# A change to a kernel

A Trainium2 kernel in raw Bass. Each change is traced through the code before it is run; then its result is given, and at the end why.

## The inputs

The reference program's inputs, by name, type and shape:

~~~text
dense_ctx: float32 [2048, 16]
ids: int32 [2048, 32]
tbl_0: float32 [1000, 128]
tbl_1: float32 [12500, 128]
tbl_2: float32 [1000, 128]
tbl_3: float32 [1000, 128]
tbl_4: float32 [1250, 128]
tbl_5: float32 [12500, 128]
tbl_6: float32 [125000, 128]
tbl_7: float32 [1000, 128]
tbl_8: float32 [1250, 128]
tbl_9: float32 [12500, 128]
tbl_10: float32 [1000, 128]
tbl_11: float32 [1000, 128]
tbl_12: float32 [1250, 128]
tbl_13: float32 [1000, 128]
tbl_14: float32 [12500, 128]
tbl_15: float32 [12500, 128]
tbl_16: float32 [1000, 128]
tbl_17: float32 [1000, 128]
tbl_18: float32 [12500, 128]
tbl_19: float32 [1000, 128]
tbl_20: float32 [1000, 128]
tbl_21: float32 [1000, 128]
tbl_22: float32 [1000, 128]
tbl_23: float32 [1000, 128]
tbl_24: float32 [1000, 128]
tbl_25: float32 [12500, 128]
tbl_26: float32 [12500, 128]
tbl_27: float32 [12500, 128]
tbl_28: float32 [1000, 128]
tbl_29: float32 [1000, 128]
tbl_30: float32 [1000, 128]
tbl_31: float32 [1000, 128]
W_top1: float32 [512, 512]
b_top1: float32 [512]
W_top2: float32 [512, 256]
b_top2: float32 [256]
W_top3: float32 [256, 1]
~~~

## The kernel

This version passes the check below.

~~~python
from contextlib import ExitStack
import concourse.bass as bass
from concourse import mybir
F32 = mybir.dt.float32
F32R = mybir.dt.float32r
I32 = mybir.dt.int32
ALU = mybir.AluOpType
ACT = mybir.ActivationFunctionType
P = 128
N_FEAT = 32
N_DENSE = 16
HALF = N_FEAT // 2
N_SEL = 12
SEL_ROWS = 1000
SEL_K = 8
SEL_P = SEL_ROWS // SEL_K
SEL_P16 = SEL_P // 16 * 16
K_HALF = SEL_K // 2
N_GATH = N_FEAT - N_SEL
CHUNK = 4
CHUNKS = [(c, min(CHUNK, N_GATH - c)) for c in range(0, N_GATH, CHUNK)]
NC = len(CHUNKS)
PAIR = 2 * P
Q = P // 4
UNITS = N_SEL // 2
UNIT_SLOTS = 2
HALF_SLOTS = 3
RAW_SLOTS = 4
def feature_slots(shapes):
    small = [f for f in range(N_FEAT) if shapes[f][0] == SEL_ROWS]
    selected = small[:N_SEL]
    return selected, [f for f in range(N_FEAT) if f not in selected]
def weight_rows(slots):
    def pair(a, b):
        i, j = sorted((slots[a], slots[b]))
        return i * N_FEAT - i * (i + 1) // 2 + j - i - 1
    n_pairs = N_FEAT * (N_FEAT - 1) // 2
    rows = []
    for g in range(HALF):
        for f in range(N_FEAT):
            h = f - HALF
            if f < HALF:
                rows.append(pair(f, g + HALF))
            elif h < g:
                rows.append(pair(f, g + HALF))
            elif h > g:
                rows.append(pair(g, h))
            else:
                rows.append(n_pairs + g)
    return rows
def dlrm_tower(nc, dense, ids, ids_selected, tables_selected, tables_gathered,
               w1, b1, w2, b2, w3, identity, row_numbers, upper_mask, out):
    n_samples = ids.shape[0]
    n_tiles = n_samples // P
    n_pairs = n_tiles // 2
    last = n_pairs - 1
    h1_n, h2_n = w2.shape
    K1, K2, K3 = w1.shape[0] // P, h1_n // P, h2_n // P
    assert n_pairs >= 3 and (K1, K2, K3) == (4, 4, 2) and NC == 5 and UNITS == 6 and n_pairs >= 4
    with ExitStack() as ctx:
        def sb(name, shape, dt=F32):
            return ctx.enter_context(nc.sbuf_tensor(name, shape, dt))
        def psum(name, shape, dt=F32):
            return ctx.enter_context(nc.psum_tensor(name, shape, dt))
        def sem(name):
            return ctx.enter_context(nc.semaphore(name))
        rows_T = sb("rows_T", [P, 2, P, N_FEAT])
        table_hi = sb("table_hi", [P, N_SEL, SEL_K, P], F32R)
        table_lo = sb("table_lo", [P, N_SEL, SEL_K, P], F32R)
        gathered = sb("gathered", [P, 2, N_GATH, P])
        onehot = sb("onehot", [P, HALF_SLOTS, K_HALF, 2, PAIR], F32R)
        id_rows = sb("id_rows", [P, UNIT_SLOTS, 2, PAIR], I32)
        tile_ids = sb("tile_ids", [P, n_tiles, N_GATH], I32)
        dense_sb = sb("dense_sb", [P, n_tiles, N_DENSE])
        ident = sb("ident", [P, P])
        row_no = sb("row_no", [P, SEL_K])
        mask = sb("mask", [P, HALF, HALF], I32)
        pairs = sb("pairs", [P, 2, N_FEAT, N_FEAT])
        w1_sb = sb("w1_sb", [P, K1, h1_n])
        w2_sb = sb("w2_sb", [P, K2, h2_n])
        vectors = sb("vectors", [P, K2 + 2 * K3])
        b1_sb, b2_sb, w3_sb = vectors[:, 0:K2], vectors[:, K2:K2 + K3], vectors[:, K2 + K3:]
        x0 = sb("x0", [P, K1, PAIR])
        x1 = sb("x1", [P, K2, PAIR])
        x2 = x0[:, 0:K3, :]
        y_sb = x1[:, 0, 0:2 * Q].rearrange("p (t s) -> p t s", t=2)
        raw_slots = [pairs[:, 0, :, :].rearrange("p g f -> p (g f)"),
                     pairs[:, 1, :, :].rearrange("p g f -> p (g f)"),
                     x0[:, :, :].rearrange("p k s -> p (k s)"),
                     x1[:, :, :].rearrange("p k s -> p (k s)")]
        def raw(f):
            return raw_slots[f % RAW_SLOTS]
        sel_ps = psum("sel_ps", [P, 2, 2, PAIR])
        gram_ps = psum("gram_ps", [P, 4 * 16 * N_FEAT])
        work_ps = psum("work_ps", [P, 2, CHUNK, P])
        chunk_bank = [0, 1, 1, 0, 0, 1, 0, 1, 0, 1]
        pairs_bank = [0, 1]
        def layer_ps(bank, n):
            return work_ps[:, bank, 2 * n:2 * n + 2, :].rearrange("p a s -> p (a s)")
        def doubles():
            return gram_ps[:, :].rearrange("p (s a g) -> p s a g", a=2, g=N_FEAT)
        def singles():
            return gram_ps[:, 0:P * N_FEAT // 4].rearrange("p (s g) -> p s g", g=N_FEAT)
        row_no_in = sem("row_no_in")
        ident_in = sem("ident_in")
        consts_in = sem("consts_in")
        weights_in = sem("weights_in")
        table_in = [sem(f"table_in{f}") for f in range(N_SEL)]
        id_row_in = [sem(f"id_row_in{s}") for s in range(UNIT_SLOTS)]
        first_ids_in = sem("first_ids_in")
        tile_ids_in = sem("tile_ids_in")
        chunk_in = [[sem(f"chunk_in{b}_{c}") for c in range(NC)] for b in range(2)]
        hi_ready = sem("hi_ready")
        table_ready = sem("table_ready")
        onehot_ready = sem("onehot_ready")
        onehot_used = sem("onehot_used")
        sel_moved = sem("sel_moved")
        chunk_turned = sem("chunk_turned")
        chunk_moved = sem("chunk_moved")
        gram_done = sem("gram_done")
        gram_read = sem("gram_read")
        pairs_merged = sem("pairs_merged")
        pairs_ready = sem("pairs_ready")
        x0_done = sem("x0_done")
        x0_ready = sem("x0_ready")
        x1_done = sem("x1_done")
        x1_ready = sem("x1_ready")
        x2_done = sem("x2_done")
        x2_ready = sem("x2_ready")
        y_done = sem("y_done")
        y_ready = sem("y_ready")
        out_stored = sem("out_stored")
        def at(i, o, per_pair, more=0):
            return i * per_pair + (o * per_pair + more)
        def out_rows(first):
            return out[:, bass.ds(first, PAIR)].rearrange("o (t q s) -> (o q) t s", t=2, q=4)
        def known_first(i, o):
            return isinstance(i, int) and i + o == 0
        block = ctx.enter_context(nc.Block())
        @block.sync
        def _(sp):
            def load_id_rows(i, o, u):
                slot = u % UNIT_SLOTS
                if u >= UNIT_SLOTS:
                    sp.wait_ge(onehot_ready, at(i, o, 2 * UNITS, 2 * (u - UNIT_SLOTS + 1)))
                elif not known_first(i, o):
                    sp.wait_ge(onehot_ready, at(i, o - 1, 2 * UNITS, 2 * (u + UNITS - UNIT_SLOTS + 1)))
                rows = ids_selected[2 * u:2 * u + 2, bass.ds(at(i, o, PAIR), PAIR)]
                sp.dma_start(id_rows[:, slot, :, :], rows.unsqueeze(0).broadcast_to([P, 2, PAIR])
                             ).then_inc(id_row_in[slot], 16)
            def load_table(f):
                if f >= RAW_SLOTS:
                    sp.wait_ge(table_ready, f - RAW_SLOTS + 1)
                sp.dma_start(raw(f)[0:SEL_P16, :], tables_selected[f, 0:SEL_P16, :]).then_inc(table_in[f], 16)
                sp.dma_start(raw(f)[SEL_P16:SEL_P, :], tables_selected[f, SEL_P16:SEL_P, :]
                             ).then_inc(table_in[f], 16)
            sp.dma_start(row_no[:, :], row_numbers).then_inc(row_no_in, 16)
            load_id_rows(0, 0, 0)
            load_table(0)
            load_table(1)
            load_id_rows(0, 0, 1)
            load_table(2)
            sp.dma_start(ident[:, :], identity).then_inc(ident_in, 16)
            load_table(3)
            for u in range(2, UNITS):
                load_table(2 * u)
                load_id_rows(0, 0, u)
                load_table(2 * u + 1)
            sp.dma_start(mask[:, :, :], upper_mask).then_inc(consts_in, 16)
            for q in range(4):
                sp.dma_start(dense_sb[32 * q:32 * q + 32, :, :],
                             dense.rearrange("(t s q) k -> q s t k", s=P // 4, q=4)[q]).then_inc(consts_in, 16)
            for src, dst in ((w1.rearrange("(k p) n -> p k n", p=P), w1_sb[:, :, :]),
                             (w2.rearrange("(k p) n -> p k n", p=P), w2_sb[:, :, :]),
                             (w3, w3_sb[:, :]), (b1, b1_sb[:, :]), (b2, b2_sb[:, :])):
                sp.dma_start(dst, src).then_inc(weights_in, 16)
            with sp.Fori(0, n_pairs - 1) as i:
                for u in range(UNITS):
                    load_id_rows(i, 1, u)
            sp.wait_ge(out_stored, n_pairs * 16)
        @block.gpsimd
        def _(pool):
            for p in range(n_pairs):
                for t in range(2):
                    if p == 0 and t == 0:
                        pool.wait_ge(first_ids_in, 16)
                    elif p == 0:
                        pool.wait_ge(tile_ids_in, 16)
                    for c, (first, n) in enumerate(CHUNKS):
                        if p > 0:
                            pool.wait_ge(chunk_turned, 2 * NC * (p - 1) + NC * t + c + 1)
                        pool.nop(nofuse=True)
                        for g in range(first, first + n):
                            slot_id = tile_ids[:, 2 * p + t, g:g + 1]
                            nc.gpsimd.indirect_dma_start(
                                gathered[:, t, g, :], None, tables_gathered[g],
                                bass.IndirectOffsetOnAxis(ap=slot_id, axis=0)).then_inc(chunk_in[t][c], 16)
        @block.tensor
        def _(pe):
            def turn(i, o, cc, bank=None):
                t, c = divmod(cc, NC)
                first, n = CHUNKS[c]
                pe.wait_ge(chunk_in[t][c], at(i, o, 16 * n, 16 * n))
                first_pair = known_first(i, o)
                if bank is not None:
                    pe.wait_ge(chunk_moved, at(i, o, 2 * NC, cc))
                elif cc == 1 and not first_pair:
                    pe.wait_ge(sel_moved, at(i, o, UNITS, 2))
                elif cc in (3, 5) and not first_pair:
                    pe.wait_ge(x0_ready, at(i, o - 1, 2, 1 if cc == 3 else 2))
                elif cc in (6, 7) and not first_pair:
                    pe.wait_ge(x1_ready, at(i, o - 1, 2, cc - 5))
                elif cc >= 2:
                    earlier = max(b for b in range(cc) if chunk_bank[b] == chunk_bank[cc])
                    pe.wait_ge(chunk_moved, at(i, o, 2 * NC, earlier + 1))
                for g in range(n):
                    last_op = nc.tensor.transpose(work_ps[:, chunk_bank[cc] if bank is None else bank, g, :], gathered[:, t, first + g, :],
                                                  ident[:, :])
                last_op.then_inc(chunk_turned, 1)
            def select(i, o, u):
                for h in range(2):
                    pe.wait_ge(onehot_ready, at(i, o, 2 * UNITS, 2 * u + h + 1))
                    if h == 0 and u >= 2:
                        pe.wait_ge(sel_moved, at(i, o, UNITS, u - 1))
                    elif h == 0 and not known_first(i, o):
                        pe.wait_ge(sel_moved, at(i, o - 1, UNITS, UNITS + u - 1))
                    for e in range(2):
                        for kk in range(K_HALF):
                            k = h * K_HALF + kk
                            for part in (table_hi, table_lo):
                                last_op = nc.tensor.matmul(sel_ps[:, u % 2, e, :], part[0:SEL_P, 2 * u + e, k, :],
                                                           onehot[0:SEL_P, (2 * u + h) % HALF_SLOTS, kk, e, :],
                                                           start=(e == 0 and k == 0 and part is table_hi),
                                                           stop=(e == 1 and k == SEL_K - 1 and part is table_lo))
                    last_op.then_inc(onehot_used, 1)
            def gram_waits(i, o, t):
                pe.wait_ge(chunk_moved, at(i, o, 2 * NC, NC * (t + 1)))
                pe.wait_ge(sel_moved, at(i, o, UNITS, UNITS))
                if not (known_first(i, o) and t == 0):
                    pe.wait_ge(gram_read, at(i, o, 2, t))
            def gram_doubles(t):
                for s in range(P // 4):
                    for j in range(2):
                        rows = rows_T[:, t, 4 * s + 2 * j:4 * s + 2 * j + 2, :].rearrange("p a g -> p (a g)")
                        last_op = nc.tensor.matmul(gram_ps[64 * j:64 * j + 64, 64 * s:64 * s + 64], rows, rows,
                                                   start=True, stop=True)
                last_op.then_inc(gram_done, 1)
            def gram_singles(t):
                for s in range(P // 4):
                    for j in range(4):
                        rows = rows_T[:, t, 4 * s + j, :]
                        last_op = nc.tensor.matmul(singles()[32 * j:32 * j + 32, s, :], rows, rows,
                                                   start=True, stop=True)
                last_op.then_inc(gram_done, 1)
            def turn_pairs(i, o, t, bank):
                pe.wait_ge(pairs_ready, at(i, o, 2, t + 1))
                for k in range(K1):
                    g = HALF + k * (P // N_FEAT)
                    last_op = nc.tensor.transpose(
                        work_ps[:, bank, k, :],
                        pairs[:, t, g:g + P // N_FEAT, :].rearrange("p g f -> p (g f)"), ident[:, :])
                last_op.then_inc(x0_done, 1)
            def layer3(i, o, bank=1):
                pe.wait_ge(x2_ready, at(i, o, 1, 1))
                for k in range(K3):
                    samples = x2[:, k, :].rearrange("p (t q s) -> p q t s", t=2, q=4)
                    for q in range(4):
                        last_op = nc.tensor.matmul(
                            work_ps[32 * q:32 * q + 32, bank, 0, 0:2 * Q].rearrange("p (t s) -> p t s", t=2),
                            w3_sb[:, k:k + 1].to_broadcast([P, 32]), samples[:, q, :, :],
                            start=(k == 0), stop=(k == K3 - 1))
                last_op.then_inc(y_done, 1)
            def layer1(i, o, m):
                for n in range(2):
                    for k in range(K1):
                        first = (2 * m + n) * P
                        last_op = nc.tensor.matmul(layer_ps(m, n), w1_sb[:, k, first:first + P],
                                                   x0[:, k, :], start=(k == 0), stop=(k == K1 - 1))
                last_op.then_inc(x1_done, 1)
            def layer2(i, o):
                pe.wait_ge(x1_ready, at(i, o, 2, 2))
                for n in range(K3):
                    for k in range(K2):
                        last_op = nc.tensor.matmul(layer_ps(0, n), w2_sb[:, k, n * P:(n + 1) * P],
                                                   x1[:, k, :], start=(k == 0), stop=(k == K2 - 1))
                last_op.then_inc(x2_done, 1)
            def to_first_gram(i, o):
                turn(i, o, 0)
                select(i, o, 2)
                turn(i, o, 1)
                pe.wait_ge(chunk_moved, at(i, o, 2 * NC, 1))
                turn_pairs(i, o - 1, 0, pairs_bank[0])
                select(i, o, 3)
                turn(i, o, 2)
                turn(i, o, 3)
                select(i, o, 4)
                pe.wait_ge(chunk_moved, at(i, o, 2 * NC, 3))
                turn_pairs(i, o - 1, 1, pairs_bank[1])
                turn(i, o, 4)
                select(i, o, 5)
                turn(i, o, 5)
                for m in range(2):
                    pe.wait_ge(chunk_moved, at(i, o, 2 * NC, 5 + m))
                    layer1(i, o - 1, m)
                gram_waits(i, o, 0)
                gram_doubles(0)
                turn(i, o, 6)
                turn(i, o, 7)
            for u in range(UNITS):
                pe.wait_ge(table_ready, 2 * u + 2)
                select(0, 0, u)
                if u == 1:
                    pe.wait_ge(ident_in, 16)
                for cc in ((), (0,), (1, 2), (3, 4), (5,), (6, 7))[u]:
                    turn(0, 0, cc)
            gram_waits(0, 0, 0)
            gram_doubles(0)
            select(0, 1, 0)
            turn(0, 0, 8)
            turn(0, 0, 9)
            select(0, 1, 1)
            gram_waits(0, 0, 1)
            gram_singles(1)
            pe.wait_ge(weights_in, 80)
            with pe.Fori(0, n_pairs - 2) as i:
                to_first_gram(i, 1)
                select(i, 2, 0)
                turn(i, 1, 8)
                turn(i, 1, 9)
                select(i, 2, 1)
                pe.wait_ge(chunk_moved, at(i, 1, 2 * NC, 9))
                layer2(i, 0)
                gram_waits(i, 1, 1)
                gram_singles(1)
                layer3(i, 0)
            def layer1_tile(t):
                pe.wait_ge(x0_ready, 2 * last + t + 1)
                for n in range(K2):
                    for k in range(K1):
                        last_op = nc.tensor.matmul(work_ps[:, 1 - t, n, :], w1_sb[:, k, n * P:(n + 1) * P],
                                                   x0[:, k, t * P:(t + 1) * P],
                                                   start=(k == 0), stop=(k == K1 - 1))
                last_op.then_inc(x1_done, 1)
            def layer2_tile(t):
                pe.wait_ge(x1_ready, 2 * last + t + 1)
                for n in range(K3):
                    for k in range(K2):
                        last_op = nc.tensor.matmul(work_ps[:, 1 - t, n, :], w2_sb[:, k, n * P:(n + 1) * P],
                                                   x1[:, k, t * P:(t + 1) * P],
                                                   start=(k == 0), stop=(k == K2 - 1))
                last_op.then_inc(x2_done, 1)
            def layer3_tile(t):
                pe.wait_ge(x2_ready, last + t + 1)
                for k in range(K3):
                    for q in range(4):
                        first = t * P + q * Q
                        last_op = nc.tensor.matmul(work_ps[32 * q:32 * q + 32, 1 - t, K3, 0:Q],
                                                   w3_sb[:, k:k + 1].to_broadcast([P, 32]),
                                                   x2[:, k, first:first + Q],
                                                   start=(k == 0), stop=(k == K3 - 1))
                last_op.then_inc(y_done, 1)
            to_first_gram(0, last)
            pe.wait_ge(chunk_moved, 2 * NC * last + 7)
            layer2(0, last - 1)
            turn(0, last, 8, 1)
            layer3(0, last - 1, 0)
            turn(0, last, 9, 1)
            pe.wait_ge(y_ready, last)
            turn_pairs(0, last, 0, 0)
            gram_waits(0, last, 1)
            gram_singles(1)
            layer1_tile(0)
            turn_pairs(0, last, 1, 0)
            layer1_tile(1)
            layer2_tile(0)
            layer2_tile(1)
            layer3_tile(0)
            layer3_tile(1)
        @block.scalar
        def _(act):
            def move_chunk(i, o, cc, bank=None):
                t, c = divmod(cc, NC)
                first, n = CHUNKS[c]
                act.wait_ge(chunk_turned, at(i, o, 2 * NC, cc + 1))
                nc.scalar.activation(
                    rows_T[:, t, :, N_SEL + first:N_SEL + first + n],
                    work_ps[:, chunk_bank[cc] if bank is None else bank, 0:n, :].rearrange("p f s -> p s f"), ACT.Copy).then_inc(chunk_moved, 1)
            def move_unit(i, o, u):
                if u == 0 and not known_first(i, o):
                    act.wait_ge(gram_done, at(i, o, 2))
                act.wait_ge(onehot_used, at(i, o, 2 * UNITS, 2 * u + 2))
                nc.scalar.activation(rows_T[:, :, :, 2 * u:2 * u + 2].rearrange("p t s e -> p (t s) e"),
                                     sel_ps[:, u % 2, :, :].rearrange("p e s -> p s e"), ACT.Copy
                                     ).then_inc(sel_moved, 1)
            def move_x0(i, o, t, bank):
                act.wait_ge(x0_done, at(i, o, 2, t + 1))
                nc.scalar.activation(
                    x0[:, :, t * P:(t + 1) * P].rearrange("p k (s q) -> p k q s", q=4),
                    work_ps[:, bank, :, :].rearrange("p k (q s) -> p k q s", q=4), ACT.Copy).then_inc(x0_ready, 1)
            def move_x1(i, o, m):
                act.wait_ge(x1_done, at(i, o, 2, m + 1))
                if m == 0 and not known_first(i, o):
                    act.wait_ge(out_stored, at(i, o, 16))
                for n in range(2 * m, 2 * m + 2):
                    last_op = nc.scalar.activation(x1[:, n, :], layer_ps(m, n % 2), ACT.Relu,
                                                   bias=b1_sb[:, n:n + 1])
                last_op.then_inc(x1_ready, 1)
            def move_x2(i, o):
                act.wait_ge(x2_done, at(i, o, 1, 1))
                for n in range(K3):
                    last_op = nc.scalar.activation(x2[:, n, :], layer_ps(0, n), ACT.Relu,
                                                   bias=b2_sb[:, n:n + 1])
                last_op.then_inc(x2_ready, 1)
            def move_y(i, o, bank=1):
                act.wait_ge(y_done, at(i, o, 1, 1))
                nc.scalar.activation(y_sb, work_ps[:, bank, 0, 0:2 * Q].rearrange("p (t s) -> p t s", t=2),
                                     ACT.Copy).then_inc(y_ready, 1)
                act.wait_ge(y_ready, at(i, o, 1, 1))
                act.dma_start(out_rows(at(i, o, PAIR)), y_sb[0:P:32, :, :]).then_inc(out_stored, 16)
            def to_first_gram(i, o):
                move_chunk(i, o, 0)
                move_unit(i, o, 2)
                move_chunk(i, o, 1)
                move_x0(i, o - 1, 0, pairs_bank[0])
                move_unit(i, o, 3)
                move_chunk(i, o, 2)
                move_chunk(i, o, 3)
                move_unit(i, o, 4)
                move_x0(i, o - 1, 1, pairs_bank[1])
                move_chunk(i, o, 4)
                move_unit(i, o, 5)
                move_chunk(i, o, 5)
                move_x1(i, o - 1, 0)
                move_x1(i, o - 1, 1)
            def step_and_next(i, o):
                to_first_gram(i, o)
                for cc in range(6, 2 * NC):
                    move_chunk(i, o, cc)
                move_x2(i, o - 1)
                move_unit(i, o + 1, 0)
                move_y(i, o - 1)
                move_unit(i, o + 1, 1)
            act.dma_start(tile_ids[:, 0, :], ids[0:P, :]).then_inc(first_ids_in, 16)
            act.dma_start(tile_ids[:, 1:, :], ids[P:, :].rearrange("(t p) g -> p t g", p=P)
                          ).then_inc(tile_ids_in, 16)
            def split_table(f):
                act.wait_ge(table_in[f], 32)
                nc.scalar.activation(table_hi[0:SEL_P, f, :, :].rearrange("p k d -> p (k d)"),
                                     raw(f)[0:SEL_P, :], ACT.Copy).then_inc(hi_ready, 1)
            split_table(0)
            split_table(1)
            for u in range(UNITS):
                if u + 1 < UNITS:
                    split_table(2 * u + 2)
                    split_table(2 * u + 3)
                move_unit(0, 0, u)
                for cc in ((), (0,), (1, 2), (3, 4), (5,), (6, 7))[u]:
                    move_chunk(0, 0, cc)
            move_chunk(0, 0, 8)
            move_chunk(0, 0, 9)
            move_unit(0, 1, 0)
            move_unit(0, 1, 1)
            act.wait_ge(weights_in, 80)
            step_and_next(0, 1)
            with act.Fori(0, n_pairs - 3) as i:
                step_and_next(i, 2)
            to_first_gram(0, last)
            move_chunk(0, last, 6)
            move_chunk(0, last, 7)
            move_x2(0, last - 1)
            move_chunk(0, last, 8, 1)
            move_y(0, last - 1, 0)
            move_chunk(0, last, 9, 1)
            def move_x1_tile(t):
                act.wait_ge(x1_done, 2 * last + t + 1)
                if t == 0:
                    act.wait_ge(out_stored, 16 * last)
                for n in range(K2):
                    last_op = nc.scalar.activation(x1[:, n, t * P:(t + 1) * P], work_ps[:, 1 - t, n, :],
                                                   ACT.Relu, bias=b1_sb[:, n:n + 1])
                last_op.then_inc(x1_ready, 1)
            def move_x2_tile(t):
                act.wait_ge(x2_done, last + t + 1)
                for n in range(K3):
                    last_op = nc.scalar.activation(x2[:, n, t * P:(t + 1) * P], work_ps[:, 1 - t, n, :],
                                                   ACT.Relu, bias=b2_sb[:, n:n + 1])
                last_op.then_inc(x2_ready, 1)
            def move_y_tile(t):
                act.wait_ge(y_done, last + t + 1)
                nc.scalar.activation(y_sb[:, t, :], work_ps[:, 1 - t, K3, 0:Q], ACT.Copy).then_inc(y_ready, 1)
            move_x0(0, last, 0, 0)
            move_x0(0, last, 1, 0)
            move_x1_tile(0)
            move_x1_tile(1)
            move_x2_tile(0)
            move_x2_tile(1)
            move_y_tile(0)
            move_y_tile(1)
            act.wait_ge(y_ready, last + 2)
            act.dma_start(out_rows(last * PAIR), y_sb[0:P:32, :, :]).then_inc(out_stored, 16)
        @block.vector
        def _(dve):
            def compare(i, o, u, halves=(0, 1)):
                slot = u % UNIT_SLOTS
                dve.wait_ge(id_row_in[slot], at(i, o, 16 * UNITS // UNIT_SLOTS, 16 * (u // UNIT_SLOTS + 1)))
                for h in halves:
                    if not (known_first(i, o) and 2 * u + h < HALF_SLOTS):
                        dve.wait_ge(onehot_used, at(i, o, 2 * UNITS, 2 * u + h - HALF_SLOTS + 1))
                    for kk in range(K_HALF):
                        k = h * K_HALF + kk
                        for e in range(2):
                            last_op = nc.vector.tensor_scalar(onehot[:, (2 * u + h) % HALF_SLOTS, kk, e, :],
                                                              id_rows[:, slot, e, :], row_no[:, k:k + 1], None,
                                                              ALU.is_equal)
                    last_op.then_inc(onehot_ready, 1)
            def turn_doubles(i, o, q):
                if q == 0:
                    dve.wait_ge(gram_done, at(i, o, 2, 1))
                quadrant = slice(32 * q, 32 * q + 32)
                last_op = nc.vector.transpose(pairs[quadrant, 0, :, :],
                                              doubles()[quadrant, :, q % 2, :].rearrange("p s g -> p g s"))
                if q == 3:
                    last_op.then_inc(gram_read, 1)
            def turn_singles(i, o):
                dve.wait_ge(gram_done, at(i, o, 2, 2))
                nc.vector.transpose(pairs[:, 1, :, :], singles().rearrange("p s g -> p g s")
                                    ).then_inc(gram_read, 1)
            def merge_pairs(i, o, t):
                dve.wait_ge(gram_read, at(i, o, 2, t + 1))
                dve.nop(nofuse=True)
                nc.vector.copy_predicated(pairs[:, t, HALF:, HALF:], mask[:, :, :], pairs[:, t, 0:HALF, 0:HALF]
                                          ).then_inc(pairs_merged, 1)
                dve.wait_ge(pairs_merged, at(i, o, 2, t + 1))
                diagonal = pairs[:, t, HALF:, :].rearrange("p g f -> p (g f)")[:, HALF::N_FEAT + 1]
                nc.vector.tensor_copy(diagonal, dense_sb[:, bass.ds(at(i, o, 2, t), 1), :].rearrange(
                    "p t k -> p (t k)")).then_inc(pairs_ready, 1)
            def split_table(f):
                dve.wait_ge(hi_ready, f + 1)
                nc.vector.tensor_tensor(table_lo[0:SEL_P, f, :, :].rearrange("p k d -> p (k d)"),
                                        raw(f)[0:SEL_P, :],
                                        table_hi[0:SEL_P, f, :, :].rearrange("p k d -> p (k d)").bitcast(F32),
                                        ALU.subtract).then_inc(table_ready, 1)
            def to_first_gram(i, o):
                turn_singles(i, o - 1)
                compare(i, o, 3, (1,))
                merge_pairs(i, o - 1, 1)
                compare(i, o, 4)
                compare(i, o, 5)
            def gram0_and_next(i, o):
                compare(i, o + 1, 0)
                compare(i, o + 1, 1, (0,))
                for q in range(4):
                    turn_doubles(i, o, q)
                compare(i, o + 1, 1, (1,))
                merge_pairs(i, o, 0)
                compare(i, o + 1, 2)
                compare(i, o + 1, 3, (0,))
            dve.wait_ge(row_no_in, 16)
            compare(0, 0, 0)
            split_table(0)
            split_table(1)
            compare(0, 0, 1, (0,))
            split_table(2)
            compare(0, 0, 1, (1,))
            split_table(3)
            for u in range(2, UNITS):
                compare(0, 0, u, (0,))
                split_table(2 * u)
                split_table(2 * u + 1)
                compare(0, 0, u, (1,))
            dve.wait_ge(consts_in, 80)
            gram0_and_next(0, 0)
            with dve.Fori(0, n_pairs - 2) as i:
                to_first_gram(i, 1)
                gram0_and_next(i, 1)
            to_first_gram(0, last)
            for q in range(4):
                turn_doubles(0, last, q)
            merge_pairs(0, last, 0)
            turn_singles(0, last)
            merge_pairs(0, last, 1)
def kernel(**inputs):
    import numpy as np
    import concourse.bacc as bacc
    from concourse.bass_utils import run_bass_kernel_spmd
    tables = [np.asarray(inputs[f"tbl_{f}"]) for f in range(N_FEAT)]
    selected, gathered = feature_slots([t.shape for t in tables])
    ids = np.asarray(inputs["ids"])
    arrays = {
        "dense": np.asarray(inputs["dense_ctx"]),
        "ids": ids[:, gathered],
        "ids_selected": ids[:, selected].T,
        "tables_selected": np.stack([tables[f].reshape(SEL_P, SEL_K * P) for f in selected]),
        **{f"table_{f}": tables[f] for f in gathered},
        "w1": np.asarray(inputs["W_top1"])[weight_rows(selected + gathered)],
        "b1": np.asarray(inputs["b_top1"]).reshape(-1, P).T,
        "w2": np.asarray(inputs["W_top2"]),
        "b2": np.asarray(inputs["b_top2"]).reshape(-1, P).T,
        "w3": np.asarray(inputs["W_top3"]).reshape(-1, P).T,
        "identity": np.eye(P, dtype=np.float32),
        "row_numbers": np.arange(P * SEL_K, dtype=np.float32).reshape(P, SEL_K),
        "upper_mask": np.tile(np.triu(np.ones((HALF, HALF), np.int32), 1), (P, 1, 1)),
    }
    arrays = {name: np.ascontiguousarray(a) for name, a in arrays.items()}
    nc = bacc.Bacc("TRN2", target_bir_lowering=False, num_devices=1)
    dram = {name: nc.dram_tensor(name, a.shape, mybir.dt.from_np(a.dtype), kind="ExternalInput").ap()
            for name, a in arrays.items()}
    n_samples = ids.shape[0]
    out = nc.dram_tensor("out", (1, n_samples), F32, kind="ExternalOutput").ap()
    dlrm_tower(nc, dram["dense"], dram["ids"], dram["ids_selected"], dram["tables_selected"],
               [dram[f"table_{f}"] for f in gathered], dram["w1"], dram["b1"], dram["w2"], dram["b2"],
               dram["w3"], dram["identity"], dram["row_numbers"], dram["upper_mask"], out)
    result = run_bass_kernel_spmd(nc, [arrays], core_ids=[0])
    return result.results[0]["out"].reshape(n_samples, 1)
~~~

## The check

Each version is built for the chip and then run in the instruction-level simulator with its race detector on. The run must end, and the outputs must be finite and agree with the reference within bounds. A version can fail by a data race, a semaphore race, a deadlock, NaN or inf, wrong values, a read of memory that it has not written, or a refusal by the build. The simulator fills memory that was never written with NaN and refuses most reads of bytes that still belong to an earlier tile. The race detector takes semaphore waits and drains, with what follows from them, as order. Queue order serves between TensorE's matmuls and transposes, except in the row-tile case below; on another engine it does not order a compute instruction's write after an earlier compute instruction's read, whatever the distance. It also counts as data races, when nothing orders them, two engines on one PSUM bank and 32-partition quadrant, reads included; two matmuls from different row tiles of one tiling mode into one bank and quadrant; and two Pool instructions in which different Q7 cores both read or both write the same 16 partitions, the cores being counted from each operand's start partition. A wait on an engine's compute instruction covers its earlier compute instructions. Most reads of SBUF or PSUM bytes last written under another tensor's name are refused, padding included.

## Change 1, to the kernel above

~~~diff
--- before.py
+++ after.py
@@ -26,6 +26,7 @@
 UNIT_SLOTS = 2
 HALF_SLOTS = 3
 RAW_SLOTS = 4
+SPLIT_K = 2
 def feature_slots(shapes):
     small = [f for f in range(N_FEAT) if shapes[f][0] == SEL_ROWS]
     selected = small[:N_SEL]
@@ -130,6 +131,9 @@
         y_done = sem("y_done")
         y_ready = sem("y_ready")
         out_stored = sem("out_stored")
+        x0_half_ready = sem("x0_half_ready")
+        x1_half_ready = sem("x1_half_ready")
+        x2_half_ready = sem("x2_half_ready")
         def at(i, o, per_pair, more=0):
             return i * per_pair + (o * per_pair + more)
         def out_rows(first):
@@ -170,13 +174,17 @@
             for q in range(4):
                 sp.dma_start(dense_sb[32 * q:32 * q + 32, :, :],
                              dense.rearrange("(t s q) k -> q s t k", s=P // 4, q=4)[q]).then_inc(consts_in, 16)
+            load_id_rows(0, 1, 0)
+            load_id_rows(0, 1, 1)
             for src, dst in ((w1.rearrange("(k p) n -> p k n", p=P), w1_sb[:, :, :]),
                              (w2.rearrange("(k p) n -> p k n", p=P), w2_sb[:, :, :]),
                              (w3, w3_sb[:, :]), (b1, b1_sb[:, :]), (b2, b2_sb[:, :])):
                 sp.dma_start(dst, src).then_inc(weights_in, 16)
-            with sp.Fori(0, n_pairs - 1) as i:
+            for u in range(2, UNITS):
+                load_id_rows(0, 1, u)
+            with sp.Fori(0, n_pairs - 2) as i:
                 for u in range(UNITS):
-                    load_id_rows(i, 1, u)
+                    load_id_rows(i, 2, u)
             sp.wait_ge(out_stored, n_pairs * 16)
         @block.gpsimd
         def _(pool):
@@ -335,6 +343,8 @@
                 layer3(i, 0)
             def layer1_tile(t):
                 pe.wait_ge(x0_ready, 2 * last + t + 1)
+                if t == 1:
+                    pe.wait_ge(x0_half_ready, 1)
                 for n in range(K2):
                     for k in range(K1):
                         last_op = nc.tensor.matmul(work_ps[:, 1 - t, n, :], w1_sb[:, k, n * P:(n + 1) * P],
@@ -343,6 +353,8 @@
                 last_op.then_inc(x1_done, 1)
             def layer2_tile(t):
                 pe.wait_ge(x1_ready, 2 * last + t + 1)
+                if t == 1:
+                    pe.wait_ge(x1_half_ready, 1)
                 for n in range(K3):
                     for k in range(K2):
                         last_op = nc.tensor.matmul(work_ps[:, 1 - t, n, :], w2_sb[:, k, n * P:(n + 1) * P],
@@ -351,6 +363,8 @@
                 last_op.then_inc(x2_done, 1)
             def layer3_tile(t):
                 pe.wait_ge(x2_ready, last + t + 1)
+                if t == 1:
+                    pe.wait_ge(x2_half_ready, 1)
                 for k in range(K3):
                     for q in range(4):
                         first = t * P + q * Q
@@ -471,17 +485,23 @@
             move_chunk(0, last, 8, 1)
             move_y(0, last - 1, 0)
             move_chunk(0, last, 9, 1)
+            def move_x0_half():
+                act.wait_ge(x0_done, 2 * last + 2)
+                nc.scalar.activation(
+                    x0[:, 0:K1 // 2, P:].rearrange("p k (s q) -> p k q s", q=4),
+                    work_ps[:, 0, 0:K1 // 2, :].rearrange("p k (q s) -> p k q s", q=4), ACT.Copy
+                    ).then_inc(x0_ready, 1)
             def move_x1_tile(t):
                 act.wait_ge(x1_done, 2 * last + t + 1)
                 if t == 0:
                     act.wait_ge(out_stored, 16 * last)
-                for n in range(K2):
+                for n in range(K2 if t == 0 else K2 // 2):
                     last_op = nc.scalar.activation(x1[:, n, t * P:(t + 1) * P], work_ps[:, 1 - t, n, :],
                                                    ACT.Relu, bias=b1_sb[:, n:n + 1])
                 last_op.then_inc(x1_ready, 1)
             def move_x2_tile(t):
                 act.wait_ge(x2_done, last + t + 1)
-                for n in range(K3):
+                for n in range(K3 if t == 0 else K3 // 2):
                     last_op = nc.scalar.activation(x2[:, n, t * P:(t + 1) * P], work_ps[:, 1 - t, n, :],
                                                    ACT.Relu, bias=b2_sb[:, n:n + 1])
                 last_op.then_inc(x2_ready, 1)
@@ -489,7 +509,7 @@
                 act.wait_ge(y_done, last + t + 1)
                 nc.scalar.activation(y_sb[:, t, :], work_ps[:, 1 - t, K3, 0:Q], ACT.Copy).then_inc(y_ready, 1)
             move_x0(0, last, 0, 0)
-            move_x0(0, last, 1, 0)
+            move_x0_half()
             move_x1_tile(0)
             move_x1_tile(1)
             move_x2_tile(0)
@@ -536,10 +556,14 @@
                     "p t k -> p (t k)")).then_inc(pairs_ready, 1)
             def split_table(f):
                 dve.wait_ge(hi_ready, f + 1)
-                nc.vector.tensor_tensor(table_lo[0:SEL_P, f, :, :].rearrange("p k d -> p (k d)"),
-                                        raw(f)[0:SEL_P, :],
-                                        table_hi[0:SEL_P, f, :, :].rearrange("p k d -> p (k d)").bitcast(F32),
-                                        ALU.subtract).then_inc(table_ready, 1)
+                raw_f = raw(f).rearrange("p (k d) -> p k d", d=P)
+                for k in range(0, SEL_K, SPLIT_K):
+                    last_op = nc.vector.tensor_tensor(
+                        table_lo[0:SEL_P, f, k:k + SPLIT_K, :].rearrange("p k d -> p (k d)"),
+                        raw_f[0:SEL_P, k:k + SPLIT_K, :].rearrange("p k d -> p (k d)"),
+                        table_hi[0:SEL_P, f, k:k + SPLIT_K, :].rearrange("p k d -> p (k d)").bitcast(F32),
+                        ALU.subtract)
+                last_op.then_inc(table_ready, 1)
             def to_first_gram(i, o):
                 turn_singles(i, o - 1)
                 compare(i, o, 3, (1,))
@@ -550,8 +574,11 @@
                 compare(i, o + 1, 0)
                 compare(i, o + 1, 1, (0,))
                 for q in range(4):
+                    if q == 2 and known_first(i, o):
+                        compare(i, o + 1, 1, (1,))
                     turn_doubles(i, o, q)
-                compare(i, o + 1, 1, (1,))
+                if not known_first(i, o):
+                    compare(i, o + 1, 1, (1,))
                 merge_pairs(i, o, 0)
                 compare(i, o + 1, 2)
                 compare(i, o + 1, 3, (0,))
@@ -579,6 +606,20 @@
             merge_pairs(0, last, 0)
             turn_singles(0, last)
             merge_pairs(0, last, 1)
+            dve.wait_ge(x0_done, 2 * last + 2)
+            nc.vector.tensor_copy(x0[:, K1 // 2:, P:].rearrange("p k (s q) -> p k q s", q=4),
+                                  work_ps[:, 0, K1 // 2:, :].rearrange("p k (q s) -> p k q s", q=4)
+                                  ).then_inc(x0_half_ready, 1)
+            dve.wait_ge(x1_done, 2 * last + 2)
+            for n in range(K2 // 2, K2):
+                last_op = nc.vector.tensor_scalar(x1[:, n, P:], work_ps[:, 0, n, :], b1_sb[:, n:n + 1], 0.0,
+                                                  ALU.add, ALU.max)
+            last_op.then_inc(x1_half_ready, 1)
+            dve.wait_ge(x2_done, last + 2)
+            for n in range(K3 // 2, K3):
+                last_op = nc.vector.tensor_scalar(x2[:, n, P:], work_ps[:, 0, n, :], b2_sb[:, n:n + 1], 0.0,
+                                                  ALU.add, ALU.max)
+            last_op.then_inc(x2_half_ready, 1)
 def kernel(**inputs):
     import numpy as np
     import concourse.bacc as bacc
~~~

### Trace

1. The hunks in order.
- `SPLIT_K = 2`: new constant.
- Three new semaphores: `x0_half_ready`, `x1_half_ready`, `x2_half_ready`.
- SP: `load_id_rows(0, 1, 0)` and `(0, 1, 1)` move ahead of the weight loads; pair 1's units 2..5 are unrolled; the loop becomes `n_pairs - 2` trips with o = 2. Touches `id_rows`, `id_row_in`, `onehot_ready`.
- PE tail: `layer1_tile(1)`, `layer2_tile(1)`, `layer3_tile(1)` each wait on one new semaphore for 1.
- ACT tail: `move_x0_half` copies `work_ps[:, 0, 0:2, :]` into `x0[:, 0:2, P:]`; `move_x1_tile(1)` covers n = 0, 1; `move_x2_tile(1)` covers n = 0.
- DVE `split_table`: one `tensor_tensor` becomes four, k = 0, 2, 4, 6; `table_ready` on the last.
- DVE `gram0_and_next`: for the first pair, `compare(0, 1, 1, (1,))` moves between `turn_doubles` q = 1 and q = 2.
- DVE tail: reads `work_ps[:, 0, 2:, :]` into `x0`, then `work_ps[:, 0, 2:4]` into `x1`, then `work_ps[:, 0, 1]` into `x2`.

2. SP reordering. Are the loads the same set? Before: pairs 1..n_pairs−1 through i + 1. After: pair 1 unrolled, then i + 2 for i = 0..n_pairs−3, which is pairs 2..n_pairs−1. The wait values are unchanged, since `at` depends on i + o only.
Can the weights, now behind two waits, be held for ever? `load_id_rows(0, 1, 0)` waits `onehot_ready >= 2*(0+6-2+1) = 10`, and u = 1 waits for 12. These are pair 0's compares. They need `onehot_used` up to 9 from PE's prologue selects, which need `table_ready` and `sel_moved`; all of these come before `pe.wait_ge(weights_in, 80)` and `act.wait_ge(weights_in, 80)`. The table loads are issued earlier on SP. The five weight DMAs go out after 12 is reached, so no cycle forms.
`load_id_rows(0, 1, 2)` waits `onehot_ready >= 12 + 2 = 14`, which DVE's `compare(0, 1, 0)` supplies without weights.

3. `split_table` on DVE. `raw(f)` is [128, 1024]; with d = 128 it is [128, 8, 128]. Each piece is 2 × 128 = 256 elements on partitions 0..124, and the four pieces cover k = 0..7 disjointly in `table_lo`. All follow `dve.wait_ge(hi_ready, f + 1)`. The increment sits on the last piece, and a wait on an engine's compute instruction covers its earlier compute instructions, so SP's `wait_ge(table_ready, f - RAW_SLOTS + 1)` and PE's `wait_ge(table_ready, 2 * u + 2)` still cover all four. Both SBUF inputs start at partition 0. The count stays one per table.

4. The moved compare. `compare(0, 1, 1, (1,))` waits `id_row_in[1] >= 48 + 16 = 64` and `onehot_used >= 12 + 3 - 3 + 1 = 13`. Value 13 comes from h = 0 of `select(0, 1, 0)`, which PE issues straight after `gram_doubles(0)`. That select waits `onehot_ready >= 13` (DVE's earlier `compare(0, 1, 0)`) and `sel_moved >= 5`. It does not wait on `gram_read`, so delaying q = 2 and q = 3 behind this compare closes no loop. The order of `onehot_ready` increments is unchanged: 13, 14, 15, 16. It writes `onehot` slot 3 % 3 = 0, last read by the matmuls that give `onehot_used` 13, which is the wait it holds. In the loop, i is a register and o = 1, so `known_first` is false and the old order stands.

5. PSUM layout. `work_ps` is [128, 2, 4, 128] fp32. One index of the second dimension is 4 × 128 × 4 = 2048 bytes, one bank. `sel_ps` takes 2 × 2 × 256 × 4 = 4096 bytes, `gram_ps` 2048 × 4 = 8192, `work_ps` 4096; the total is 16384, all eight banks, so every tensor starts on a bank boundary. `work_ps[:, 0, 0:2, :]` is therefore bytes 0..1023 and `work_ps[:, 0, 2:4, :]` bytes 1024..2047 of the same bank, on all 128 partitions.

6. The x0 split. PE's `turn_pairs(0, last, 1, 0)` writes bank 0 and brings `x0_done` to 2·last + 2. ACT: `act.wait_ge(x0_done, 2 * last + 2)`, then a read of `work_ps[:, 0, 0:K1 // 2, :]`. DVE: `dve.wait_ge(x0_done, 2 * last + 2)`, then a read of `work_ps[:, 0, K1 // 2:, :]`. Each read is ordered after PE's write.
Does anything order the two reads against each other? Take DVE after ACT first. DVE's earlier waits are `gram_done`, `gram_read`, `pairs_merged` and `x0_done`. Through PE these carry the ACT events PE had seen before the transposes: the latest is `x0_ready >= 2·last + 1` in `layer1_tile(0)`, which is `move_x0(0, last, 0, 0)`. `move_x0_half` gives 2·last + 2, and it cannot precede the transposes it waits for. So DVE's read is not ordered after it.
Now ACT after DVE. ACT never waits on `x0_half_ready`; only PE does, in `layer1_tile(1)`, later. So ACT's read is not ordered after DVE's either.
Both engines are released by the same increment and read one bank in all four quadrants. The Trainium skill, page "PSUM — Partial Sum Buffer", states that a ScalarE read and a VectorE read on one bank and quadrant collide even at disjoint columns, and that guarding must go by bank and quadrant, not by address. The check counts this pair as a data race, reads included. The missing order does not depend on the schedule.

7. The x1 and x2 splits. `layer1_tile(1)` writes bank 1 − 1 = 0 after both `x0_ready >= 2·last + 2` and `x0_half_ready >= 1`, so its write follows both reads of step 6. Then ACT reads n = 0, 1 and DVE reads n = 2, 3 of bank 0, each after `x1_done >= 2·last + 2`, with no wait between them: the same conflict. `x2_done >= last + 2` releases ACT on n = 0 and DVE on n = 1 of bank 0: a third one. Both come later than step 6.

8. SBUF side of the new writes. DVE writes `x0[:, 2:, P:]`. Its last readers are `layer1` of pair last−1 on PE, earlier in PE's queue than the transposes behind `x0_done`, so that wait covers them. DVE writes `x1[:, 2:4, P:]`; `y_sb` is `x1[:, 0, 0:64]`, so they are disjoint, and `layer2(0, last - 1)` precedes `x1_done` 2·last + 2. DVE writes `x2[:, 1, P:]`, which is `x0[:, 1, P:]`, read by `layer1_tile(1)` ahead of `x2_done` last + 2. These writes are all ordered.

9. Legality and counts. The DVE copy has one PSUM input in fp32 and three free dimensions on each side. The `tensor_scalar` has one PSUM input, one SBUF pointer scalar and an immediate 0.0; add then max is the bias and Relu. DVE reads `b1_sb` and `b2_sb` for the first time; the order from `weights_in` follows through PE's wait for 80 and then `x1_done`. Each new semaphore is incremented once and waited for at 1. `x0_ready`, `x1_ready` and `x2_ready` keep their counts. Three more semaphores is small against the 256 on the core, of which some are reserved.

10. Forecast. The SP, `split_table` and compare changes close on their waits, with no deadlock and no wrong count. The tail split leaves ACT and DVE reading bank 0 of `work_ps` with no semaphore between them, first at `move_x0_half` against the DVE `tensor_copy`, then twice more. This holds on every schedule, so the run should stop with a PSUM bank conflict reported as a data race in the last pair.

Verdict before the run: it fails with a data race (chance of passing: 3 in 100).

### Result

The version failed with a data race.

~~~text
PsumBankConflict: PSUM bank conflict (core 0): Activation READ(work_ps) and the earlier DVE READ(work_ps) both use PSUM bank 6, partitions 0-31, and nothing orders them: the earlier instruction is DVE instruction #889 and engine Activation is only synchronized with DVE instructions through #888.
Prior Instruction I-3791 : DVE TensorCopy wait:S[x0_done]>=16 out=[dt.float32@x0_set+640:[[1024, 128], [256, 2], [1, 4], [4, 32]]] in=[dt.float32@work_ps_set+256:[[1024, 128], [1, 256]]]  update:S[x0_half_ready]++1
Current Instruction I-3243 : ACT Activation wait:S[x0_done]>=16 out=[dt.float32@x0_set+128:[[1024, 128], [256, 2], [1, 4], [4, 32]]] in=[dt.float32@work_ps_set:[[1024, 128], [1, 256]], 0, 1, 0] func=ActivationFunctionType.Copy  update:S[x0_ready]++1
~~~

## Trying a fix

Step 6 already found this. Activation's I-3243 is `move_x0_half`; DVE's I-3791, instruction #889, is the tail `tensor_copy` at `work_ps` + 256. Both wait only for `x0_done` >= 16 and read bank 6. Step 7's two later pairs need the same cure: a separate bank for DVE's half.

~~~diff
--- before.py
+++ after.py
@@ -99,4 +99,9 @@
         def layer_ps(bank, n):
             return work_ps[:, bank, 2 * n:2 * n + 2, :].rearrange("p a s -> p (a s)")
+        def shared_ps(j, n):
+            if j < n // 2:
+                return work_ps[:, 0, j, :]
+            first = (j - n // 2) * P
+            return sel_ps[:, 0, 0, first:first + P]
         def doubles():
             return gram_ps[:, :].rearrange("p (s a g) -> p s a g", a=2, g=N_FEAT)
@@ -261,10 +266,10 @@
                                                    start=True, stop=True)
                 last_op.then_inc(gram_done, 1)
-            def turn_pairs(i, o, t, bank):
+            def turn_pairs(i, o, t, bank, split=False):
                 pe.wait_ge(pairs_ready, at(i, o, 2, t + 1))
                 for k in range(K1):
                     g = HALF + k * (P // N_FEAT)
                     last_op = nc.tensor.transpose(
-                        work_ps[:, bank, k, :],
+                        shared_ps(k, K1) if split else work_ps[:, bank, k, :],
                         pairs[:, t, g:g + P // N_FEAT, :].rearrange("p g f -> p (g f)"), ident[:, :])
                 last_op.then_inc(x0_done, 1)
@@ -348,5 +353,6 @@
                 for n in range(K2):
                     for k in range(K1):
-                        last_op = nc.tensor.matmul(work_ps[:, 1 - t, n, :], w1_sb[:, k, n * P:(n + 1) * P],
+                        last_op = nc.tensor.matmul(work_ps[:, 1, n, :] if t == 0 else shared_ps(n, K2),
+                                                   w1_sb[:, k, n * P:(n + 1) * P],
                                                    x0[:, k, t * P:(t + 1) * P],
                                                    start=(k == 0), stop=(k == K1 - 1))
@@ -358,5 +364,6 @@
                 for n in range(K3):
                     for k in range(K2):
-                        last_op = nc.tensor.matmul(work_ps[:, 1 - t, n, :], w2_sb[:, k, n * P:(n + 1) * P],
+                        last_op = nc.tensor.matmul(work_ps[:, 1, n, :] if t == 0 else shared_ps(n, K3),
+                                                   w2_sb[:, k, n * P:(n + 1) * P],
                                                    x1[:, k, t * P:(t + 1) * P],
                                                    start=(k == 0), stop=(k == K2 - 1))
@@ -385,5 +392,5 @@
             gram_singles(1)
             layer1_tile(0)
-            turn_pairs(0, last, 1, 0)
+            turn_pairs(0, last, 1, 0, True)
             layer1_tile(1)
             layer2_tile(0)
@@ -609,14 +616,14 @@
             dve.wait_ge(x0_done, 2 * last + 2)
             nc.vector.tensor_copy(x0[:, K1 // 2:, P:].rearrange("p k (s q) -> p k q s", q=4),
-                                  work_ps[:, 0, K1 // 2:, :].rearrange("p k (q s) -> p k q s", q=4)
+                                  sel_ps[:, 0, 0, :].rearrange("p (k q s) -> p k q s", k=K1 // 2, q=4)
                                   ).then_inc(x0_half_ready, 1)
             dve.wait_ge(x1_done, 2 * last + 2)
             for n in range(K2 // 2, K2):
-                last_op = nc.vector.tensor_scalar(x1[:, n, P:], work_ps[:, 0, n, :], b1_sb[:, n:n + 1], 0.0,
+                last_op = nc.vector.tensor_scalar(x1[:, n, P:], shared_ps(n, K2), b1_sb[:, n:n + 1], 0.0,
                                                   ALU.add, ALU.max)
             last_op.then_inc(x1_half_ready, 1)
             dve.wait_ge(x2_done, last + 2)
             for n in range(K3 // 2, K3):
-                last_op = nc.vector.tensor_scalar(x2[:, n, P:], work_ps[:, 0, n, :], b2_sb[:, n:n + 1], 0.0,
+                last_op = nc.vector.tensor_scalar(x2[:, n, P:], shared_ps(n, K3), b2_sb[:, n:n + 1], 0.0,
                                                   ALU.add, ALU.max)
             last_op.then_inc(x2_half_ready, 1)
~~~

DVE's three tail reads move to the first bank of `sel_ps`, while ACT stays in `work_ps`. PE's `gram_waits(0, last, 1)` has already waited for every `sel_moved` of the last pair, so the bank is free before the transposes. The existing half-ready waits protect its reuse. No count or PSUM allocation changes. The remaining risk is a wrong block mapping or a fault that the first message hid. Chance of passing: 92 in 100.

The patched version passed the check.

The run confirms the bank split in the simulator; the patched version was not run on a chip. The patch cures the fault: all three tail splits have separate banks, with no added wait and no overlap or part of the change given up. No further place shows this slip. The "three tail reads" named before this run are four DVE instructions, because the x1 loop issues two. The SP, `split_table` and compare hunks were not tested alone.

## Why change 1 failed

Two engines on one PSUM bank and quadrant need an order, reads included. The Trainium skill, "PSUM — Partial Sum Buffer", is the source; it reports a collision error and wrong data on a chip when ScalarE and VectorE reads overlap, even at disjoint columns. Before the change, ACT alone evacuated that bank in the tail, through `move_x0(0, last, 1, 0)`, `move_x1_tile(1)` and `move_x2_tile(1)` among others.

The trace in hindsight. The forecast was right, and step 6 decided it by testing the order in both directions. One detail is inexact, and it does not touch the verdict. Step 6's list of DVE's earlier waits leaves out others, such as `onehot_used` and `id_row_in`, which do not order the two reads either. Step 5 inferred the bank boundaries from the 16384-byte total without the allocator's code; the bank number in the message agrees with that layout. The x1 and x2 conflicts of step 7 were not reported, since the check stopped at the first; they follow from the same rule, and the patched version moves DVE's share of both to the first bank of `sel_ps`. That version keeps the SP reordering, the four-piece `split_table` and the moved compare, so the conclusions of steps 2 to 4 agree with its passing run.

To carry over. When a PSUM evacuation is split between ScalarE and VectorE, work out the bank and quadrant of each engine's slice; disjoint columns of one bank and quadrant behind a shared producer wait still collide, and the two slices need separate banks, separate quadrants, or an order between the two engines.
